# First LSTM step taken from gathered node features instead of gathered gate-table rows, with layer 1's features also written to DRAM by rows

A Trainium2 kernel in raw Bass, reviewed for correctness before it was run.

## The reference

~~~python
import numpy as np
import jax
import jax.numpy as jnp
def _softmax(x, axis=-1):
    return jax.nn.softmax(x, axis=axis)
def _gelu(x):
    return jax.nn.gelu(x, approximate=True)
def _silu(x):
    return jax.nn.silu(x)
def _sigmoid(x):
    return jax.nn.sigmoid(x)
def _layernorm(x, axis=-1, eps=1e-05):
    m = jnp.mean(x, axis=axis, keepdims=True)
    v = jnp.var(x, axis=axis, keepdims=True)
    return (x - m) / jnp.sqrt(v + eps)
def _scatter_add(tgt, idx, src, axis=0):
    return tgt.at[idx].add(src)
def _segment_sum(src, seg, n):
    return jax.ops.segment_sum(src, seg, n)
kernel_name = 'mk_gnn_resnorm_d1_gnn_r8_8e2565'
def setup_inputs(seed: int=0):
    np.random.seed(seed)
    _w = jnp.asarray
    def _rec_inputs():
        import jax
        import jax.numpy as jnp
        _gk = jax.random.key(seed)
        x = -0.0002928 + 1 * jax.random.normal(jax.random.fold_in(_gk, 1), (4096, 128), jnp.float32)
        src = jax.random.randint(jax.random.fold_in(_gk, 2), (131072,), 0, 4096, jnp.int32)
        dst = jax.random.randint(jax.random.fold_in(_gk, 3), (131072,), 0, 4096, jnp.int32)
        _o = jnp.argsort(dst, stable=True)
        src = src[_o]
        dst = dst[_o]
        return (x, src, dst)
    x, src, dst = _rec_inputs()
    def _L0_gnn_setup():
        import jax, jax.numpy as jnp
        import numpy as np
        N = 4096
        D = 16
        C = 128
        H = 128
        def _lstm_last(seq, wih, whh, bih, bhh):
            n = seq.shape[1]
            h0 = jnp.zeros((n, wih.shape[0] // 4), seq.dtype)
            b = bih + bhh
            def step(carry, x_t):
                h, c = carry
                g = x_t @ wih.T + h @ whh.T + b
                i, f, gg, o = jnp.split(g, 4, axis=-1)
                c = jax.nn.sigmoid(f) * c + jax.nn.sigmoid(i) * jnp.tanh(gg)
                h = jax.nn.sigmoid(o) * jnp.tanh(c)
                return ((h, c), None)
            (h, _), _ = jax.lax.scan(step, (h0, h0), seq)
            return h
        def _sage_conv(x, src, wih, whh, bih, bhh, wl, bl, wr):
            n, c = x.shape
            d = src.shape[0] // n
            msgs = x[src].reshape(n, d, c)
            aggr = _lstm_last(jnp.swapaxes(msgs, 0, 1), wih, whh, bih, bhh)
            return aggr @ wl.T + bl + x @ wr.T
        key = jax.random.key(seed)
        ks = jax.random.split(key, 20)
        x = jax.random.normal(ks[0], (N, C), dtype=jnp.float32)
        src = jax.random.randint(ks[1], (N * D,), 0, N, dtype=jnp.int32)
        dst = jnp.repeat(jnp.arange(N, dtype=jnp.int32), D)
        edge_index = jnp.stack([src, dst])
        s = 1.0 / np.sqrt(C)
        def mat(k, o, i):
            return jax.random.uniform(k, (o, i), jnp.float32, -s, s)
        def vec(k, o):
            return jax.random.uniform(k, (o,), jnp.float32, -s, s)
        inp = {'x': x, 'edge_index': edge_index}
        for k0, base in [(2, 'conv1'), (10, 'conv2')]:
            inp[f'{base}_wih'] = mat(ks[k0 + 0], 4 * C, C)
            inp[f'{base}_whh'] = mat(ks[k0 + 1], 4 * C, C)
            inp[f'{base}_bih'] = vec(ks[k0 + 2], 4 * C)
            inp[f'{base}_bhh'] = vec(ks[k0 + 3], 4 * C)
            inp[f'{base}_wl'] = mat(ks[k0 + 4], H, C)
            inp[f'{base}_bl'] = vec(ks[k0 + 5], H)
            inp[f'{base}_wr'] = mat(ks[k0 + 6], H, C)
        return inp
    _L0_gnn_all = _L0_gnn_setup()
    _L0_gnn_in = {k: v for k, v in _L0_gnn_all.items() if k in ('conv1_wih', 'conv1_whh', 'conv1_bih', 'conv1_bhh', 'conv1_wl', 'conv1_bl', 'conv1_wr', 'conv2_wih', 'conv2_whh', 'conv2_bih', 'conv2_bhh', 'conv2_wl', 'conv2_bl', 'conv2_wr')}
    del _L0_gnn_all
    return {'x': x, 'src': src, 'dst': dst, 'L0_gnn_conv1_wih': _L0_gnn_in['conv1_wih'], 'L0_gnn_conv1_whh': _L0_gnn_in['conv1_whh'], 'L0_gnn_conv1_bih': _L0_gnn_in['conv1_bih'], 'L0_gnn_conv1_bhh': _L0_gnn_in['conv1_bhh'], 'L0_gnn_conv1_wl': _L0_gnn_in['conv1_wl'], 'L0_gnn_conv1_bl': _L0_gnn_in['conv1_bl'], 'L0_gnn_conv1_wr': _L0_gnn_in['conv1_wr'], 'L0_gnn_conv2_wih': _L0_gnn_in['conv2_wih'], 'L0_gnn_conv2_whh': _L0_gnn_in['conv2_whh'], 'L0_gnn_conv2_bih': _L0_gnn_in['conv2_bih'], 'L0_gnn_conv2_bhh': _L0_gnn_in['conv2_bhh'], 'L0_gnn_conv2_wl': _L0_gnn_in['conv2_wl'], 'L0_gnn_conv2_bl': _L0_gnn_in['conv2_bl'], 'L0_gnn_conv2_wr': _L0_gnn_in['conv2_wr']}
def reference(x, src, dst, L0_gnn_conv1_wih, L0_gnn_conv1_whh, L0_gnn_conv1_bih, L0_gnn_conv1_bhh, L0_gnn_conv1_wl, L0_gnn_conv1_bl, L0_gnn_conv1_wr, L0_gnn_conv2_wih, L0_gnn_conv2_whh, L0_gnn_conv2_bih, L0_gnn_conv2_bhh, L0_gnn_conv2_wl, L0_gnn_conv2_bl, L0_gnn_conv2_wr):
    import jax
    import jax.numpy as jnp
    def _L0_gnn_ref(x, edge_index, conv1_wih, conv1_whh, conv1_bih, conv1_bhh, conv1_wl, conv1_bl, conv1_wr, conv2_wih, conv2_whh, conv2_bih, conv2_bhh, conv2_wl, conv2_bl, conv2_wr):
        import jax, jax.numpy as jnp
        import numpy as np
        N = 4096
        D = 16
        C = 128
        H = 128
        def _lstm_last(seq, wih, whh, bih, bhh):
            n = seq.shape[1]
            h0 = jnp.zeros((n, wih.shape[0] // 4), seq.dtype)
            b = bih + bhh
            def step(carry, x_t):
                h, c = carry
                g = x_t @ wih.T + h @ whh.T + b
                i, f, gg, o = jnp.split(g, 4, axis=-1)
                c = jax.nn.sigmoid(f) * c + jax.nn.sigmoid(i) * jnp.tanh(gg)
                h = jax.nn.sigmoid(o) * jnp.tanh(c)
                return ((h, c), None)
            (h, _), _ = jax.lax.scan(step, (h0, h0), seq)
            return h
        def _sage_conv(x, src, wih, whh, bih, bhh, wl, bl, wr):
            n, c = x.shape
            d = src.shape[0] // n
            msgs = x[src].reshape(n, d, c)
            aggr = _lstm_last(jnp.swapaxes(msgs, 0, 1), wih, whh, bih, bhh)
            return aggr @ wl.T + bl + x @ wr.T
        src = edge_index[0]
        h = _sage_conv(x, src, conv1_wih, conv1_whh, conv1_bih, conv1_bhh, conv1_wl, conv1_bl, conv1_wr)
        h = jax.nn.relu(h)
        out = _sage_conv(h, src, conv2_wih, conv2_whh, conv2_bih, conv2_bhh, conv2_wl, conv2_bl, conv2_wr)
        return out
    edge_index = jnp.stack([src, dst])
    x = _layernorm(x + _L0_gnn_ref(x, edge_index, L0_gnn_conv1_wih, L0_gnn_conv1_whh, L0_gnn_conv1_bih, L0_gnn_conv1_bhh, L0_gnn_conv1_wl, L0_gnn_conv1_bl, L0_gnn_conv1_wr, L0_gnn_conv2_wih, L0_gnn_conv2_whh, L0_gnn_conv2_bih, L0_gnn_conv2_bhh, L0_gnn_conv2_wl, L0_gnn_conv2_bl, L0_gnn_conv2_wr), axis=-1)
    return x
_drawn_inputs = setup_inputs
def setup_inputs(seed=0):
    import zlib
    import numpy as np
    out = dict(_drawn_inputs(seed))
    spreads = {}
    factors = {'L0_gnn_conv1_whh': 8.0,
     'L0_gnn_conv1_bih': 8.0,
     'L0_gnn_conv1_bhh': 8.0,
     'L0_gnn_conv2_whh': 4.436,
     'L0_gnn_conv2_bih': 3.63,
     'L0_gnn_conv2_bhh': 4.083}
    for name, (base, spread) in spreads.items():
        noise = np.random.default_rng([zlib.crc32(name.encode()), seed]).standard_normal(out[name].shape)
        drawn = base * np.exp(spread * noise) if base else spread * noise
        out[name] = jnp.asarray(drawn.astype(out[name].dtype))
    for name, factor in factors.items():
        out[name] = (out[name] * factor).astype(out[name].dtype)
    return out
~~~

## The kernel before

This version passed the check below.

~~~python
import concourse.bass as bass
from concourse import mybir
from contextlib import ExitStack
def sage_lstm_resnorm_kernel(nc, x, src, layers, table, out):
    fp32 = mybir.dt.float32
    fp16 = mybir.dt.float16
    i32 = mybir.dt.int32
    u32 = mybir.dt.uint32
    ALU = mybir.AluOpType
    ACT = mybir.ActivationFunctionType
    P = 128
    N, C = x.shape
    DEG = src.shape[0] // N
    NQ = 4
    GW = NQ * C
    TILE = 512
    BPT = TILE // P
    NBLK = N // P
    NT = N // TILE
    LAYERS = 2
    ROWSLOTS = 4
    W_SCALE = 2.0 ** 4
    H_SCALE = 2.0 ** 6
    Z_SCALE = W_SCALE * H_SCALE
    GATE = [1, 0, 3, 2]
    EPS = 1e-5
    W_GROUPS = 3
    TILES = DEG * NT
    ctx = ExitStack()
    with ctx:
        def sb(name, shape, dt=fp32):
            return ctx.enter_context(nc.sbuf_tensor(name, shape, dt))
        def sem(name):
            return ctx.enter_context(nc.semaphore(name))
        idx = sb("idx", [P, NBLK, DEG + 1], i32)
        stage = sb("stage", [P, NT, BPT], i32)
        ident = sb("ident", [P, P])
        x_in = sb("x_in", [P, NBLK, C])
        x_split = sb("x_split", [P, 2, N], fp16)
        h1_split = sb("h1_split", [P, 2, N], fp16)
        h1_tmp = sb("h1_tmp", [P, 2, TILE])
        h32 = sb("h32", [P, 2, TILE])
        h_hi = sb("h_hi", [P, N], fp16)
        h_lo = sb("h_lo", [P, N], fp16)
        rows = sb("rows", [P, ROWSLOTS, BPT, GW])
        cg = sb("cg", [P, NT + 2, TILE])
        sig = sb("sig", [P, 2, 3, TILE])
        prod = sb("prod", [P, 2, 2, TILE])
        tanc = sb("tanc", [P, 2, TILE])
        w_in = sb("w_in", [P, LAYERS, 2 * NQ + 2, C])
        b_in = sb("b_in", [P, LAYERS, 2, GW])
        b_sum = sb("b_sum", [P, LAYERS, GW])
        bias = sb("bias", [P, LAYERS, GW])
        w_hi = sb("w_hi", [P, LAYERS, W_GROUPS, GW], fp16)
        w_lo = sb("w_lo", [P, LAYERS, W_GROUPS, GW], fp16)
        bl1 = sb("bl1", [P, 1])
        bl2 = sb("bl2", [P, C])
        stats = sb("stats", [P, NBLK, 6])
        mv = sb("mv", [P, NBLK, 2])
        std = sb("std", [P, NBLK])
        rstd = sb("rstd", [P, NBLK])
        shift = sb("shift", [P, NBLK])
        epst = sb("epst", [P, 1])
        ps = ctx.enter_context(nc.psum_tensor("ps", [P, 8, TILE], fp32))
        y = x_in
        PARTS = ((w_hi, 0), (w_lo, 0), (w_hi, 1))
        x_loaded = [sem(f"x_loaded{k}") for k in range(NT)]
        idx_loaded = sem("idx_loaded")
        idx_wrapped = sem("idx_wrapped")
        first_loaded = sem("first_loaded")
        later_loaded = sem("later_loaded")
        ident_zero = sem("ident_zero")
        ident_ready = sem("ident_ready")
        w_transposed = sem("w_transposed")
        w_ready = sem("w_ready")
        w_hi_ready = sem("w_hi_ready")
        xT_psum = sem("xT_psum")
        x_hi_ready = sem("x_hi_ready")
        x_ready = sem("x_ready")
        table_psum = sem("table_psum")
        table_evac = sem("table_evac")
        table_stored = [sem(f"table_stored{k}") for k in range(ROWSLOTS)]
        staged = sem("staged")
        gathered = [sem(f"gathered{k}") for k in range(ROWSLOTS)]
        gather_turn = sem("gather_turn")
        rows_used = sem("rows_used")
        gates_ready = sem("gates_ready")
        acts_ready = sem("acts_ready")
        prod_ready = sem("prod_ready")
        c_ready = sem("c_ready")
        tanc_ready = sem("tanc_ready")
        h32_ready = sem("h32_ready")
        hi_ready = sem("hi_ready")
        h_ready = sem("h_ready")
        lin_ready = sem("lin_ready")
        h1_relu = sem("h1_relu")
        h1_hi = sem("h1_hi")
        h1_ready = sem("h1_ready")
        out_psum = sem("out_psum")
        y_sum = sem("y_sum")
        shift_ready = sem("shift_ready")
        b_summed = sem("b_summed")
        bias_ready = sem("bias_ready")
        xres_ready = sem("xres_ready")
        stats_ready = sem("stats_ready")
        mv_ready = sem("mv_ready")
        std_ready = sem("std_ready")
        rstd_ready = sem("rstd_ready")
        y_ready = sem("y_ready")
        stored = sem("stored")
        eps_ready = sem("eps_ready")
        block = ctx.enter_context(nc.Block())
        def blk(b):
            return slice(b * P, (b + 1) * P)
        def tl(j):
            return slice(j * TILE, (j + 1) * TILE)
        WIH, WHH, WLR = range(W_GROUPS)
        GROUPS = [(layer, g) for layer in range(LAYERS) for g in range(W_GROUPS)]
        FIRST_LOADS = 3
        LATER_LOADS = 6 * LAYERS + 2 - FIRST_LOADS
        @block.sync
        def _(sp):
            for k in range(NT):
                sp.dma_start(x_in[:, k * BPT:(k + 1) * BPT, :],
                             x[k * TILE:(k + 1) * TILE, :].rearrange("(b p) c -> p b c", p=P)
                             ).then_inc(x_loaded[k], 16)
                if k == 3:
                    sp.dma_start(idx[:, :, 0:DEG], src.rearrange("(b p t) -> p b t", p=P, t=DEG)
                                 ).then_inc(idx_loaded, 16)
            HALF = BPT // 2
            for layer in range(LAYERS):
                for m in range(NBLK // HALF):
                    n = layer * NT + m * HALF // BPT
                    b = m * HALF % BPT
                    sp.wait_ge(table_evac, layer * NBLK + (m + 1) * HALF)
                    sp.dma_start(table[layer][m * HALF * P:(m + 1) * HALF * P, :].rearrange("(b p) g -> p b g", p=P),
                                 rows[:, n % ROWSLOTS, b:b + HALF, :]).then_inc(table_stored[n % ROWSLOTS], 16)
            for k in range(NT):
                sp.wait_ge(y_ready, (k + 1) * BPT)
                sp.dma_start(out[k * TILE:(k + 1) * TILE, :].rearrange("(b p) c -> p b c", p=P),
                             y[:, k * BPT:(k + 1) * BPT, :]).then_inc(stored, 16)
            sp.wait_ge(stored, 16 * NT)
        @block.gpsimd
        def _(pool):
            nc.gpsimd.memset(ident[:, :], 0.0).then_inc(ident_zero, 1)
            pool.wait_ge(ident_zero, 1)
            nc.gpsimd.affine_select(out=ident[:, :], in_=ident[:, :], compare_op=ALU.not_equal, fill=1.0,
                                    base=0, pattern=[[-1, P]], channel_multiplier=1).then_inc(ident_ready, 1)
            def gather_step(layer, t, first):
                for j in range(NT):
                    tile = layer * TILES + t * NT + j
                    slot = j % ROWSLOTS
                    if not (first and layer == 0 and j < ROWSLOTS):
                        pool.wait_ge(rows_used, tile - ROWSLOTS + 1)
                    pool.wait_ge(staged, tile + 1)
                    pool.sem_inc(gather_turn, 1)
                    for b in range(BPT):
                        nc.gpsimd.indirect_dma_start(
                            rows[:, slot, b, :], None, table[layer],
                            bass.IndirectOffsetOnAxis(stage[:, j, b:b + 1].bitcast(u32), 0)
                        ).then_inc(gathered[slot], 16)
            for layer in range(LAYERS):
                for k in range(ROWSLOTS):
                    pool.wait_ge(table_stored[k], 2 * 16 * (layer + 1) * NT // ROWSLOTS)
                gather_step(layer, 0, True)
                with pool.Fori(1, DEG) as t:
                    gather_step(layer, t, False)
            pool.wait_ge(later_loaded, 16 * LATER_LOADS)
            pool.wait_ge(xT_psum, NT)
            for k in range(NT):
                bs = slice(k * BPT, (k + 1) * BPT)
                nc.gpsimd.tensor_tensor(x_in[:, bs, :], x_in[:, bs, :], bl2[:, None, :].to_broadcast([P, BPT, C]),
                                        ALU.add).then_inc(xres_ready, 1)
        @block.tensor
        def _(pe):
            def transpose_weights(n):
                layer, group = GROUPS[n]
                if n >= 2:
                    pe.wait_ge(w_ready, n - 1)
                cols = [2 * NQ, 2 * NQ + 1] if group == WLR else [group * NQ + q for q in GATE]
                for k, w in enumerate(cols):
                    last = nc.tensor.transpose(ps[:, n % 2, blk(k)], w_in[:, layer, w, :], ident[:, :])
                last.then_inc(w_transposed, 1)
            def transpose_x(k):
                pe.wait_ge(x_loaded[k], 16)
                if k >= 2:
                    pe.wait_ge(x_ready, k - 1)
                for b in range(BPT):
                    last = nc.tensor.transpose(ps[:, 2 + k % 2, blk(b)], x_in[:, k * BPT + b, :], ident[:, :])
                last.then_inc(xT_psum, 1)
            def table_rows(layer, k, v, bank):
                for b in range(k * BPT, (k + 1) * BPT):
                    n = layer * NBLK + b
                    if b >= 4:
                        pe.wait_ge(table_evac, n - 3)
                    for m, (w, part) in enumerate(PARTS):
                        last = nc.tensor.matmul(ps[:, bank + n % 4, :], v[:, part, blk(b)], w[:, layer, WIH, :],
                                                start=m == 0, stop=m == 2)
                    last.then_inc(table_psum, 1)
            def gates_step(layer, t, first):
                for j in range(NT):
                    tile = layer * TILES + t * NT + j
                    bank = j % 2 * NQ
                    slot = j % ROWSLOTS
                    pe.wait_ge(gathered[slot], (16 * BPT) * (layer * TILES // ROWSLOTS + t * (NT // ROWSLOTS)
                                                            + j // ROWSLOTS + 1))
                    if not (first and layer == 0 and j < 2):
                        pe.wait_ge(acts_ready, tile - 1)
                    for q in range(NQ):
                        for b in range(BPT):
                            last = nc.tensor.matmul(ps[:, bank + q, blk(b)], rows[:, slot, b, blk(q)], ident[:, :],
                                                    start=b == 0, stop=first and b == BPT - 1,
                                                    is_transpose=True, skip_group_check=True)
                    last.then_inc(rows_used, 1)
                    if first:
                        continue
                    pe.wait_ge(h_ready, tile - NT + 1)
                    for q in range(NQ):
                        for m, (w, part) in enumerate(PARTS):
                            last = nc.tensor.matmul(ps[:, bank + q, :], w[:, layer, WHH, blk(q)],
                                                    (h_hi, h_lo)[part][:, tl(j)],
                                                    start=False, stop=m == 2, skip_group_check=True)
                    last.then_inc(gates_ready, 1)
            def all_steps(layer):
                gates_step(layer, 0, True)
                with pe.Fori(1, DEG) as t:
                    gates_step(layer, t, False)
            pe.wait_ge(ident_ready, 1)
            pe.wait_ge(first_loaded, 16 * FIRST_LOADS)
            transpose_weights(0)
            transpose_x(0)
            transpose_x(1)
            pe.wait_ge(w_ready, 1)
            for k in range(NT):
                pe.wait_ge(x_ready, k + 1)
                table_rows(0, k, x_split, 4)
                if k + 2 < NT:
                    transpose_x(k + 2)
            pe.wait_ge(later_loaded, 16 * LATER_LOADS)
            for n in range(1, len(GROUPS)):
                transpose_weights(n)
            pe.wait_ge(w_ready, len(GROUPS))
            pe.wait_ge(table_evac, NBLK)
            all_steps(0)
            for j in range(NT):
                pe.wait_ge(acts_ready, TILES if j >= 4 else TILES - 1)
                for m, (w, part) in enumerate(PARTS):
                    nc.tensor.matmul(ps[:, j, :], w[:, 0, WLR, C:2 * C], x_split[:, part, tl(j)],
                                     start=m == 0, stop=False)
                pe.wait_ge(h_ready, TILES - NT + j + 1)
                for m, (w, part) in enumerate(PARTS):
                    last = nc.tensor.matmul(ps[:, j, :], w[:, 0, WLR, 0:C], (h_hi, h_lo)[part][:, tl(j)],
                                            start=False, stop=m == 2)
                last.then_inc(lin_ready, 1)
            pe.wait_ge(h1_relu, 4)
            for k in range(NT):
                pe.wait_ge(h1_ready, k + 1)
                table_rows(1, k, h1_split, 0)
            pe.wait_ge(table_evac, 2 * NBLK)
            pe.wait_ge(h1_relu, NT)
            all_steps(1)
            for k in range(NT):
                pe.wait_ge(acts_ready, 2 * TILES if k >= 4 else 2 * TILES - 1)
                pe.wait_ge(h_ready, 2 * TILES - NT + k + 1)
                for b in range(BPT):
                    n = k * BPT + b
                    for m, (w, part) in enumerate(PARTS):
                        nc.tensor.matmul(ps[:, k, blk(b)], h1_split[:, part, blk(n)], w[:, 1, WLR, C:2 * C],
                                         start=m == 0, stop=False, skip_group_check=True)
                    for m, (w, part) in enumerate(PARTS):
                        last = nc.tensor.matmul(ps[:, k, blk(b)], (h_hi, h_lo)[part][:, blk(n)],
                                                w[:, 1, WLR, 0:C],
                                                start=False, stop=m == 2, skip_group_check=True)
                last.then_inc(out_psum, 1)
        @block.scalar
        def _(act):
            wih, whh, bih, bhh, wl, bl, wr = range(7)
            def load_w(layer, at, n, w, done):
                act.dma_start(w_in[:, layer, at:at + n, :], layers[layer][w].rearrange("(q p) c -> p q c", p=P)
                              ).then_inc(done, 16)
            def load_b(layer, done):
                for k, v in enumerate((bih, bhh)):
                    act.dma_start(b_in[:, layer, k, :],
                                  layers[layer][v].rearrange("(o g) -> o g", o=1).to_broadcast([P, GW])
                                  ).then_inc(done, 16)
            load_w(0, 0, NQ, wih, first_loaded)
            load_b(0, first_loaded)
            load_w(0, NQ, NQ, whh, later_loaded)
            for layer in range(LAYERS):
                load_w(layer, 2 * NQ, 1, wl, later_loaded)
                load_w(layer, 2 * NQ + 1, 1, wr, later_loaded)
            load_w(1, 0, NQ, wih, later_loaded)
            load_w(1, NQ, NQ, whh, later_loaded)
            load_b(1, later_loaded)
            act.dma_start(bl1[:, :], layers[0][bl].rearrange("(c o) -> c o", o=1)).then_inc(later_loaded, 16)
            act.dma_start(bl2[:, :], layers[1][bl].rearrange("(o c) -> o c", o=1).to_broadcast([P, C])
                          ).then_inc(later_loaded, 16)
            for k in range(NT):
                act.wait_ge(xT_psum, k + 1)
                nc.scalar.copy(x_split[:, 0, tl(k)], ps[:, 2 + k % 2, :]).then_inc(x_hi_ready, 1)
            def tanh_c(tile, j):
                act.wait_ge(c_ready, tile + 1)
                nc.scalar.activation(tanc[:, j % 2, :], cg[:, j, :], ACT.Tanh).then_inc(tanc_ready, 1)
            def act_step(layer, t, first):
                for j in range(NT):
                    tile = layer * TILES + t * NT + j
                    bank = j % 2 * NQ
                    if first:
                        act.wait_ge(rows_used, tile + 1)
                    else:
                        act.wait_ge(gates_ready, tile + 1 - NT * (layer + 1))
                    if not (first and layer == 0 and j < 2):
                        act.wait_ge(h32_ready, tile - 1)
                    nc.scalar.activation(sig[:, j % 2, :, :], ps[:, bank:bank + 3, :], ACT.Sigmoid,
                                         scale=1.0 / Z_SCALE)
                    nc.scalar.activation(cg[:, NT + j % 2, :], ps[:, bank + 3, :], ACT.Tanh,
                                         scale=1.0 / Z_SCALE).then_inc(acts_ready, 1)
                    if not (first and j == 0):
                        tanh_c(tile - 1, (j - 1) % NT)
            def all_steps(layer):
                act_step(layer, 0, True)
                with act.Fori(1, DEG) as t:
                    act_step(layer, t, False)
                tanh_c((layer + 1) * TILES - 1, NT - 1)
            all_steps(0)
            for j in range(NT):
                act.wait_ge(lin_ready, j + 1)
                if j >= 2:
                    act.wait_ge(h1_ready, j - 1)
                nc.scalar.activation(h1_tmp[:, j % 2, :], ps[:, j, :], ACT.Relu, bias=bl1[:, :],
                                     scale=1.0 / Z_SCALE).then_inc(h1_relu, 1)
                act.wait_ge(h1_relu, j + 1)
                nc.scalar.copy(h1_split[:, 0, tl(j)], h1_tmp[:, j % 2, :]).then_inc(h1_hi, 1)
            all_steps(1)
            def normalise(k):
                act.wait_ge(shift_ready, k + 1)
                for b in range(k * BPT, (k + 1) * BPT):
                    nc.scalar.activation(y[:, b, :], y[:, b, :], ACT.Identity, bias=shift[:, b:b + 1],
                                         scale=rstd[:, b:b + 1]).then_inc(y_ready, 1)
            for k in range(NT):
                bs = slice(k * BPT, (k + 1) * BPT)
                act.wait_ge(mv_ready, (k + 1) * BPT)
                nc.scalar.activation(std[:, bs], mv[:, bs, 1], ACT.Sqrt, bias=epst[:, :]).then_inc(std_ready, 1)
                if k > 0:
                    normalise(k - 1)
            normalise(NT - 1)
        @block.vector
        def _(dve):
            nc.vector.memset(epst[:, :], EPS).then_inc(eps_ready, 1)
            def make_bias(layer):
                for k, q in enumerate(GATE):
                    nc.vector.tensor_tensor(b_sum[:, layer, blk(k)], b_in[:, layer, 0, blk(q)],
                                            b_in[:, layer, 1, blk(q)], ALU.add).then_inc(b_summed, 1)
                dve.wait_ge(b_summed, (layer + 1) * NQ)
                nc.vector.tensor_scalar(bias[:, layer, :], b_sum[:, layer, :], Z_SCALE, None, ALU.mult
                                        ).then_inc(bias_ready, 1)
            def split_weights(n):
                layer, group = GROUPS[n]
                dve.wait_ge(w_transposed, n + 1)
                if group == WLR:
                    pieces = [(slice(0, C), W_SCALE), (slice(C, 2 * C), Z_SCALE)]
                else:
                    pieces = [(slice(0, GW), Z_SCALE if group == WIH else W_SCALE)]
                for cols, scale in pieces:
                    last = nc.vector.tensor_scalar(w_hi[:, layer, group, cols], ps[:, n % 2, cols], scale, None,
                                                   ALU.mult)
                last.then_inc(w_hi_ready, 1)
                dve.wait_ge(w_hi_ready, n + 1)
                for cols, scale in pieces:
                    last = nc.vector.scalar_tensor_tensor(w_lo[:, layer, group, cols], ps[:, n % 2, cols], scale,
                                                          w_hi[:, layer, group, cols], ALU.mult, ALU.subtract)
                last.then_inc(w_ready, 1)
            def x_low(k):
                dve.wait_ge(x_hi_ready, k + 1)
                nc.vector.tensor_tensor(x_split[:, 1, tl(k)], ps[:, 2 + k % 2, :], x_split[:, 0, tl(k)],
                                        ALU.subtract).then_inc(x_ready, 1)
            def table_rows(layer, k, bank):
                n = layer * NT + k
                if n >= ROWSLOTS:
                    dve.wait_ge(table_stored[n % ROWSLOTS], 2 * 16 * (n // ROWSLOTS))
                for b in range(n * BPT, (n + 1) * BPT):
                    dve.wait_ge(table_psum, b + 1)
                    nc.vector.tensor_tensor(rows[:, n % ROWSLOTS, b % BPT, :], ps[:, bank + b % 4, :],
                                            bias[:, layer, :], ALU.add).then_inc(table_evac, 1)
            def h_start(tile, j):
                dve.wait_ge(tanc_ready, tile + 1)
                nc.vector.scalar_tensor_tensor(h32[:, j % 2, :], sig[:, j % 2, 2, :], H_SCALE, tanc[:, j % 2, :],
                                               ALU.mult, ALU.mult).then_inc(h32_ready, 1)
            def h_split(tile, j):
                dve.wait_ge(h32_ready, tile + 1)
                nc.vector.tensor_copy(h_hi[:, tl(j)], h32[:, j % 2, :]).then_inc(hi_ready, 1)
                dve.wait_ge(hi_ready, tile + 1)
                nc.vector.tensor_tensor(h_lo[:, tl(j)], h32[:, j % 2, :], h_hi[:, tl(j)], ALU.subtract
                                        ).then_inc(h_ready, 1)
            def state_step(layer, t, first):
                for j in range(NT):
                    tile = layer * TILES + t * NT + j
                    g = NT + j % 2
                    dve.wait_ge(acts_ready, tile + 1)
                    if first:
                        nc.vector.tensor_tensor(cg[:, j, :], sig[:, j % 2, 1, :], cg[:, g, :], ALU.mult
                                                ).then_inc(c_ready, 1)
                        if j > 0:
                            h_start(tile - 1, j - 1)
                    else:
                        nc.vector.tensor_tensor(prod[:, j % 2, :, :], sig[:, j % 2, 0:2, :],
                                                cg[:, j:g + 1:g - j, :], ALU.mult).then_inc(prod_ready, 1)
                        h_start(tile - 1, (j - 1) % NT)
                        dve.wait_ge(prod_ready, tile + 1 - NT * (layer + 1))
                        nc.vector.tensor_tensor(cg[:, j, :], prod[:, j % 2, 0, :], prod[:, j % 2, 1, :], ALU.add
                                                ).then_inc(c_ready, 1)
                    nc.vector.tensor_copy(stage[:, j, :], idx[:, j * BPT:(j + 1) * BPT, t + 1]).then_inc(staged, 1)
                    if not (first and j == 0):
                        h_split(tile - 1, (j - 1) % NT)
            def all_steps(layer):
                state_step(layer, 0, True)
                with dve.Fori(1, DEG) as t:
                    state_step(layer, t, False)
                h_start((layer + 1) * TILES - 1, NT - 1)
                h_split((layer + 1) * TILES - 1, NT - 1)
            dve.wait_ge(first_loaded, 16 * FIRST_LOADS)
            split_weights(0)
            make_bias(0)
            dve.wait_ge(bias_ready, 1)
            x_low(0)
            x_low(1)
            for k in range(NT):
                table_rows(0, k, 4)
                if k + 2 < NT:
                    x_low(k + 2)
                if k == 4:
                    dve.wait_ge(idx_loaded, 16)
                    nc.vector.tensor_copy(stage[:, :, :].rearrange("p j b -> p (j b)"), idx[:, :, 0]
                                          ).then_inc(staged, NT)
                    nc.vector.tensor_copy(idx[:, :, DEG], idx[:, :, 0]).then_inc(idx_wrapped, 1)
            for n in range(1, len(GROUPS)):
                split_weights(n)
            dve.wait_ge(later_loaded, 16 * LATER_LOADS)
            make_bias(1)
            dve.wait_ge(bias_ready, 2)
            dve.wait_ge(idx_wrapped, 1)
            all_steps(0)
            for j in range(NT):
                dve.wait_ge(h1_hi, j + 1)
                nc.vector.tensor_tensor(h1_split[:, 1, tl(j)], h1_tmp[:, j % 2, :], h1_split[:, 0, tl(j)],
                                        ALU.subtract).then_inc(h1_ready, 1)
            for k in range(NT):
                table_rows(1, k, 0)
            all_steps(1)
            def scales(k):
                bs = slice(k * BPT, (k + 1) * BPT)
                dve.wait_ge(std_ready, k + 1)
                nc.vector.reciprocal(rstd[:, bs], std[:, bs]).then_inc(rstd_ready, 1)
                dve.wait_ge(rstd_ready, k + 1)
                nc.vector.scalar_tensor_tensor(shift[:, bs], mv[:, bs, 0], -1.0, rstd[:, bs], ALU.mult, ALU.mult
                                               ).then_inc(shift_ready, 1)
            for k in range(NT):
                bs = slice(k * BPT, (k + 1) * BPT)
                dve.wait_ge(out_psum, k + 1)
                dve.wait_ge(xres_ready, k + 1)
                nc.vector.scalar_tensor_tensor(y[:, bs, :], ps[:, k, :].rearrange("p (b c) -> p b c", c=C),
                                               1.0 / Z_SCALE, x_in[:, bs, :], ALU.mult, ALU.add).then_inc(y_sum, 1)
                dve.wait_ge(y_sum, k + 1)
                for b in range(k * BPT, (k + 1) * BPT):
                    nc.vector.bn_stats(stats[:, b, :], y[:, b, :]).then_inc(stats_ready, 1)
                if k > 0:
                    scales(k - 1)
                for b in range(k * BPT, (k + 1) * BPT):
                    dve.wait_ge(stats_ready, b + 1)
                    nc.vector.bn_aggr(mv[:, b, :], stats[:, b, :]).then_inc(mv_ready, 1)
            scales(NT - 1)
_WEIGHTS = ["wih", "whh", "bih", "bhh", "wl", "bl", "wr"]
def kernel(**inputs):
    import numpy as np
    import concourse.bacc as bacc
    from concourse import mybir as mb
    from concourse.bass_utils import run_bass_kernel_spmd
    nc = bacc.Bacc("TRN2", target_bir_lowering=False, num_devices=1)
    arrays = {}
    def given(name):
        a = np.ascontiguousarray(inputs[name])
        arrays[f"in_{name}"] = a
        return nc.dram_tensor(f"in_{name}", a.shape, mb.dt.from_np(a.dtype), kind="ExternalInput").ap()
    x, src = given("x"), given("src")
    layers = [[given(f"L0_gnn_conv{i}_{w}") for w in _WEIGHTS] for i in (1, 2)]
    shape = inputs["x"].shape
    table = [nc.dram_tensor(f"table{i}", (shape[0], 4 * shape[1]), mb.dt.float32, kind="Internal").ap()
             for i in (1, 2)]
    out = nc.dram_tensor("out", shape, mb.dt.float32, kind="ExternalOutput").ap()
    sage_lstm_resnorm_kernel(nc, x, src, layers, table, out)
    r = run_bass_kernel_spmd(nc, [arrays], core_ids=[0])
    return r.results[0]["out"]
~~~

## The change

At the first step of each layer the hidden state is zero, so only the input projection matters. The change gathers the 512-byte feature rows for that step, transposes and splits them into `h_hi`/`h_lo`, and multiplies by the input weights directly, so the step no longer waits for the 2 KB rows of the gate table. The input gather can then run while the table is still being built and stored. For the second layer, the first layer's relu output is transposed back to rows and stored in `h1_rows`, and the bias for this step enters through the activation.

~~~diff
--- before.py
+++ after.py
@@ -1,8 +1,8 @@
 import concourse.bass as bass
 from concourse import mybir
 from contextlib import ExitStack
-def sage_lstm_resnorm_kernel(nc, x, src, layers, table, out):
+def sage_lstm_resnorm_kernel(nc, x, src, layers, table, h1_rows, out):
     fp32 = mybir.dt.float32
     fp16 = mybir.dt.float16
     i32 = mybir.dt.int32
     u32 = mybir.dt.uint32
@@ -48,8 +48,10 @@
         prod = sb("prod", [P, 2, 2, TILE])
         tanc = sb("tanc", [P, 2, TILE])
         w_in = sb("w_in", [P, LAYERS, 2 * NQ + 2, C])
         b_in = sb("b_in", [P, LAYERS, 2, GW])
+        bT_in = sb("bT_in", [P, LAYERS, 2, NQ])
+        biasT = sb("biasT", [P, LAYERS, NQ])
         b_sum = sb("b_sum", [P, LAYERS, GW])
         bias = sb("bias", [P, LAYERS, GW])
         w_hi = sb("w_hi", [P, LAYERS, W_GROUPS, GW], fp16)
         w_lo = sb("w_lo", [P, LAYERS, W_GROUPS, GW], fp16)
@@ -62,8 +64,11 @@
         shift = sb("shift", [P, NBLK])
         epst = sb("epst", [P, 1])
         ps = ctx.enter_context(nc.psum_tensor("ps", [P, 8, TILE], fp32))
         y = x_in
+        in_rows = cg[:, 0:NT, :].rearrange("p j (b c) -> p j b c", c=C)
+        H1SLOTS = 4
+        h1_out = prod[:, :, :, :].rearrange("p a b n -> p (a b) n")
         PARTS = ((w_hi, 0), (w_lo, 0), (w_hi, 1))
         x_loaded = [sem(f"x_loaded{k}") for k in range(NT)]
         idx_loaded = sem("idx_loaded")
         idx_wrapped = sem("idx_wrapped")
@@ -82,9 +87,17 @@
         table_stored = [sem(f"table_stored{k}") for k in range(ROWSLOTS)]
         staged = sem("staged")
         gathered = [sem(f"gathered{k}") for k in range(ROWSLOTS)]
         gather_turn = sem("gather_turn")
-        rows_used = sem("rows_used")
+        rows_free = sem("rows_free")
+        in_gathered = [sem(f"in_gathered{k}") for k in range(NT)]
+        inT_psum = sem("inT_psum")
+        in_hi = sem("in_hi")
+        in_split = sem("in_split")
+        h1_rows_psum = sem("h1_rows_psum")
+        h1_rows_ready = sem("h1_rows_ready")
+        h1_stored = [sem(f"h1_stored{k}") for k in range(4)]
+        biasT_ready = sem("biasT_ready")
         gates_ready = sem("gates_ready")
         acts_ready = sem("acts_ready")
         prod_ready = sem("prod_ready")
         c_ready = sem("c_ready")
@@ -116,20 +129,27 @@
             return slice(j * TILE, (j + 1) * TILE)
         WIH, WHH, WLR = range(W_GROUPS)
         GROUPS = [(layer, g) for layer in range(LAYERS) for g in range(W_GROUPS)]
         FIRST_LOADS = 3
-        LATER_LOADS = 6 * LAYERS + 2 - FIRST_LOADS
+        LATER_LOADS = 8 * LAYERS + 2 - FIRST_LOADS
+        LOOPED = TILES - NT
         @block.sync
         def _(sp):
             for k in range(NT):
                 sp.dma_start(x_in[:, k * BPT:(k + 1) * BPT, :],
                              x[k * TILE:(k + 1) * TILE, :].rearrange("(b p) c -> p b c", p=P)
                              ).then_inc(x_loaded[k], 16)
-                if k == 3:
+                if k == 1:
                     sp.dma_start(idx[:, :, 0:DEG], src.rearrange("(b p t) -> p b t", p=P, t=DEG)
                                  ).then_inc(idx_loaded, 16)
             HALF = BPT // 2
             for layer in range(LAYERS):
+                if layer == 1:
+                    for k in range(NT):
+                        sp.wait_ge(h1_rows_ready, k + 1)
+                        sp.dma_start(h1_rows[k * TILE:(k + 1) * TILE, :].rearrange("(b p) c -> p b c", p=P),
+                                     h1_out[:, k % H1SLOTS, :].rearrange("p (b c) -> p b c", c=C)
+                                     ).then_inc(h1_stored[k % H1SLOTS], 16)
                 for m in range(NBLK // HALF):
                     n = layer * NT + m * HALF // BPT
                     b = m * HALF % BPT
                     sp.wait_ge(table_evac, layer * NBLK + (m + 1) * HALF)
@@ -145,27 +165,39 @@
             nc.gpsimd.memset(ident[:, :], 0.0).then_inc(ident_zero, 1)
             pool.wait_ge(ident_zero, 1)
             nc.gpsimd.affine_select(out=ident[:, :], in_=ident[:, :], compare_op=ALU.not_equal, fill=1.0,
                                     base=0, pattern=[[-1, P]], channel_multiplier=1).then_inc(ident_ready, 1)
-            def gather_step(layer, t, first):
-                for j in range(NT):
-                    tile = layer * TILES + t * NT + j
+            def gather_inputs(layer, source):
+                for j in range(NT):
+                    for b in range(BPT):
+                        n = j * BPT + b
+                        nc.gpsimd.indirect_dma_start(
+                            in_rows[:, j, b, :], None, source,
+                            bass.IndirectOffsetOnAxis(idx[:, n, 0:1].bitcast(u32), 0)
+                        ).then_inc(in_gathered[j], 16)
+            def gather_step(layer, t):
+                for j in range(NT):
+                    tile = layer * LOOPED + (t - 1) * NT + j
                     slot = j % ROWSLOTS
-                    if not (first and layer == 0 and j < ROWSLOTS):
-                        pool.wait_ge(rows_used, tile - ROWSLOTS + 1)
+                    pool.wait_ge(rows_free, tile + 1)
                     pool.wait_ge(staged, tile + 1)
                     pool.sem_inc(gather_turn, 1)
                     for b in range(BPT):
                         nc.gpsimd.indirect_dma_start(
                             rows[:, slot, b, :], None, table[layer],
                             bass.IndirectOffsetOnAxis(stage[:, j, b:b + 1].bitcast(u32), 0)
                         ).then_inc(gathered[slot], 16)
+            pool.sem_inc(rows_free, ROWSLOTS)
+            pool.wait_ge(idx_loaded, 16)
             for layer in range(LAYERS):
+                if layer == 1:
+                    for k in range(H1SLOTS):
+                        pool.wait_ge(h1_stored[k], 16 * NT // H1SLOTS)
+                gather_inputs(layer, (x, h1_rows)[layer])
                 for k in range(ROWSLOTS):
                     pool.wait_ge(table_stored[k], 2 * 16 * (layer + 1) * NT // ROWSLOTS)
-                gather_step(layer, 0, True)
                 with pool.Fori(1, DEG) as t:
-                    gather_step(layer, t, False)
+                    gather_step(layer, t)
             pool.wait_ge(later_loaded, 16 * LATER_LOADS)
             pool.wait_ge(xT_psum, NT)
             for k in range(NT):
                 bs = slice(k * BPT, (k + 1) * BPT)
@@ -196,36 +228,52 @@
                     for m, (w, part) in enumerate(PARTS):
                         last = nc.tensor.matmul(ps[:, bank + n % 4, :], v[:, part, blk(b)], w[:, layer, WIH, :],
                                                 start=m == 0, stop=m == 2)
                     last.then_inc(table_psum, 1)
-            def gates_step(layer, t, first):
+            def gates(layer, group, j, bank, start):
+                for q in range(NQ):
+                    for m, (w, part) in enumerate(PARTS):
+                        last = nc.tensor.matmul(ps[:, bank + q, :], w[:, layer, group, blk(q)],
+                                                (h_hi, h_lo)[part][:, tl(j)],
+                                                start=start and m == 0, stop=m == 2, skip_group_check=True)
+                last.then_inc(gates_ready, 1)
+            def first_step(layer):
+                for j in range(NT):
+                    pe.wait_ge(in_gathered[j], 16 * BPT * (layer + 1))
+                    for b in range(BPT):
+                        last = nc.tensor.transpose(ps[:, j, blk(b)], in_rows[:, j, b, :], ident[:, :])
+                    last.then_inc(inT_psum, 1)
+                for j in range(NT):
+                    if j < 2:
+                        pe.wait_ge(in_split, layer * NT + (j + 1) * NQ)
+                    else:
+                        pe.wait_ge(acts_ready, layer * TILES + j - 1)
+                    gates(layer, WIH, j, j % 2 * NQ, True)
+            def gates_step(layer, t):
                 for j in range(NT):
                     tile = layer * TILES + t * NT + j
                     bank = j % 2 * NQ
                     slot = j % ROWSLOTS
-                    pe.wait_ge(gathered[slot], (16 * BPT) * (layer * TILES // ROWSLOTS + t * (NT // ROWSLOTS)
-                                                            + j // ROWSLOTS + 1))
-                    if not (first and layer == 0 and j < 2):
-                        pe.wait_ge(acts_ready, tile - 1)
+                    pe.wait_ge(gathered[slot], (16 * BPT) * (layer * LOOPED // ROWSLOTS
+                                                            + (t - 1) * (NT // ROWSLOTS) + j // ROWSLOTS + 1))
+                    pe.wait_ge(acts_ready, tile - 1)
                     for q in range(NQ):
                         for b in range(BPT):
                             last = nc.tensor.matmul(ps[:, bank + q, blk(b)], rows[:, slot, b, blk(q)], ident[:, :],
-                                                    start=b == 0, stop=first and b == BPT - 1,
+                                                    start=b == 0, stop=False,
                                                     is_transpose=True, skip_group_check=True)
-                    last.then_inc(rows_used, 1)
-                    if first:
-                        continue
+                    last.then_inc(rows_free, 1)
                     pe.wait_ge(h_ready, tile - NT + 1)
-                    for q in range(NQ):
-                        for m, (w, part) in enumerate(PARTS):
-                            last = nc.tensor.matmul(ps[:, bank + q, :], w[:, layer, WHH, blk(q)],
-                                                    (h_hi, h_lo)[part][:, tl(j)],
-                                                    start=False, stop=m == 2, skip_group_check=True)
-                    last.then_inc(gates_ready, 1)
+                    gates(layer, WHH, j, bank, False)
             def all_steps(layer):
-                gates_step(layer, 0, True)
+                first_step(layer)
                 with pe.Fori(1, DEG) as t:
-                    gates_step(layer, t, False)
+                    gates_step(layer, t)
+            def h1_by_rows(j):
+                pe.wait_ge(h1_relu, j + 1)
+                for b in range(BPT):
+                    last = nc.tensor.transpose(ps[:, j, blk(b)], h1_tmp[:, j % 2, blk(b)], ident[:, :])
+                last.then_inc(h1_rows_psum, 1)
             pe.wait_ge(ident_ready, 1)
             pe.wait_ge(first_loaded, 16 * FIRST_LOADS)
             transpose_weights(0)
             transpose_x(0)
@@ -251,14 +299,17 @@
                 for m, (w, part) in enumerate(PARTS):
                     last = nc.tensor.matmul(ps[:, j, :], w[:, 0, WLR, 0:C], (h_hi, h_lo)[part][:, tl(j)],
                                             start=False, stop=m == 2)
                 last.then_inc(lin_ready, 1)
-            pe.wait_ge(h1_relu, 4)
+                if j > 0:
+                    h1_by_rows(j - 1)
+            h1_by_rows(NT - 1)
+            pe.wait_ge(h1_rows_ready, 4)
             for k in range(NT):
                 pe.wait_ge(h1_ready, k + 1)
                 table_rows(1, k, h1_split, 0)
             pe.wait_ge(table_evac, 2 * NBLK)
-            pe.wait_ge(h1_relu, NT)
+            pe.wait_ge(h1_rows_ready, NT)
             all_steps(1)
             for k in range(NT):
                 pe.wait_ge(acts_ready, 2 * TILES if k >= 4 else 2 * TILES - 1)
                 pe.wait_ge(h_ready, 2 * TILES - NT + k + 1)
@@ -291,8 +342,13 @@
                 load_w(layer, 2 * NQ + 1, 1, wr, later_loaded)
             load_w(1, 0, NQ, wih, later_loaded)
             load_w(1, NQ, NQ, whh, later_loaded)
             load_b(1, later_loaded)
+            for layer in range(LAYERS):
+                for k, v in enumerate((bih, bhh)):
+                    with nc.allow_non_contiguous_dma("the biases with the features on the partitions, 2 KB each"):
+                        act.dma_start(bT_in[:, layer, k, :], layers[layer][v].rearrange("(q p) -> p q", p=P)
+                                      ).then_inc(later_loaded, 16)
             act.dma_start(bl1[:, :], layers[0][bl].rearrange("(c o) -> c o", o=1)).then_inc(later_loaded, 16)
             act.dma_start(bl2[:, :], layers[1][bl].rearrange("(o c) -> o c", o=1).to_broadcast([P, C])
                           ).then_inc(later_loaded, 16)
             for k in range(NT):
@@ -300,34 +356,48 @@
                 nc.scalar.copy(x_split[:, 0, tl(k)], ps[:, 2 + k % 2, :]).then_inc(x_hi_ready, 1)
             def tanh_c(tile, j):
                 act.wait_ge(c_ready, tile + 1)
                 nc.scalar.activation(tanc[:, j % 2, :], cg[:, j, :], ACT.Tanh).then_inc(tanc_ready, 1)
-            def act_step(layer, t, first):
+            def act_first(layer):
+                for j in range(NT):
+                    act.wait_ge(inT_psum, layer * NT + j + 1)
+                    nc.scalar.copy(h_hi[:, tl(j)], ps[:, j, :]).then_inc(in_hi, 1)
+                act.wait_ge(biasT_ready, layer + 1)
+                for j in range(NT):
+                    tile = layer * TILES + j
+                    bank = j % 2 * NQ
+                    act.wait_ge(gates_ready, tile + 1)
+                    if layer > 0 or j >= 2:
+                        act.wait_ge(h32_ready, tile - 1)
+                    for k, q in enumerate(GATE):
+                        to = sig[:, j % 2, k, :] if k < 3 else cg[:, NT + j % 2, :]
+                        last = nc.scalar.activation(to, ps[:, bank + k, :], ACT.Sigmoid if k < 3 else ACT.Tanh,
+                                                    bias=biasT[:, layer, q:q + 1], scale=1.0 / Z_SCALE)
+                    last.then_inc(acts_ready, 1)
+                    if j > 0:
+                        tanh_c(tile - 1, j - 1)
+            def act_step(layer, t):
                 for j in range(NT):
                     tile = layer * TILES + t * NT + j
                     bank = j % 2 * NQ
-                    if first:
-                        act.wait_ge(rows_used, tile + 1)
-                    else:
-                        act.wait_ge(gates_ready, tile + 1 - NT * (layer + 1))
-                    if not (first and layer == 0 and j < 2):
-                        act.wait_ge(h32_ready, tile - 1)
+                    act.wait_ge(gates_ready, tile + 1)
+                    act.wait_ge(h32_ready, tile - 1)
                     nc.scalar.activation(sig[:, j % 2, :, :], ps[:, bank:bank + 3, :], ACT.Sigmoid,
                                          scale=1.0 / Z_SCALE)
                     nc.scalar.activation(cg[:, NT + j % 2, :], ps[:, bank + 3, :], ACT.Tanh,
                                          scale=1.0 / Z_SCALE).then_inc(acts_ready, 1)
-                    if not (first and j == 0):
-                        tanh_c(tile - 1, (j - 1) % NT)
+                    tanh_c(tile - 1, (j - 1) % NT)
             def all_steps(layer):
-                act_step(layer, 0, True)
+                act_first(layer)
                 with act.Fori(1, DEG) as t:
-                    act_step(layer, t, False)
+                    act_step(layer, t)
                 tanh_c((layer + 1) * TILES - 1, NT - 1)
             all_steps(0)
             for j in range(NT):
                 act.wait_ge(lin_ready, j + 1)
                 if j >= 2:
                     act.wait_ge(h1_ready, j - 1)
+                    act.wait_ge(h1_rows_psum, j - 1)
                 nc.scalar.activation(h1_tmp[:, j % 2, :], ps[:, j, :], ACT.Relu, bias=bl1[:, :],
                                      scale=1.0 / Z_SCALE).then_inc(h1_relu, 1)
                 act.wait_ge(h1_relu, j + 1)
                 nc.scalar.copy(h1_split[:, 0, tl(j)], h1_tmp[:, j % 2, :]).then_inc(h1_hi, 1)
@@ -391,34 +461,45 @@
                 nc.vector.tensor_copy(h_hi[:, tl(j)], h32[:, j % 2, :]).then_inc(hi_ready, 1)
                 dve.wait_ge(hi_ready, tile + 1)
                 nc.vector.tensor_tensor(h_lo[:, tl(j)], h32[:, j % 2, :], h_hi[:, tl(j)], ALU.subtract
                                         ).then_inc(h_ready, 1)
-            def state_step(layer, t, first):
+            def state_first(layer):
+                for j in range(NT):
+                    dve.wait_ge(in_hi, layer * NT + j + 1)
+                    nc.vector.tensor_tensor(h_lo[:, tl(j)], ps[:, j, :], h_hi[:, tl(j)], ALU.subtract
+                                            ).then_inc(in_split, 1)
+                for j in range(NT):
+                    tile = layer * TILES + j
+                    dve.wait_ge(acts_ready, tile + 1)
+                    nc.vector.tensor_tensor(cg[:, j, :], sig[:, j % 2, 1, :], cg[:, NT + j % 2, :], ALU.mult
+                                            ).then_inc(c_ready, 1)
+                    if j > 0:
+                        h_start(tile - 1, j - 1)
+                        h_split(tile - 1, j - 1)
+            def state_step(layer, t):
                 for j in range(NT):
                     tile = layer * TILES + t * NT + j
                     g = NT + j % 2
                     dve.wait_ge(acts_ready, tile + 1)
-                    if first:
-                        nc.vector.tensor_tensor(cg[:, j, :], sig[:, j % 2, 1, :], cg[:, g, :], ALU.mult
-                                                ).then_inc(c_ready, 1)
-                        if j > 0:
-                            h_start(tile - 1, j - 1)
-                    else:
-                        nc.vector.tensor_tensor(prod[:, j % 2, :, :], sig[:, j % 2, 0:2, :],
-                                                cg[:, j:g + 1:g - j, :], ALU.mult).then_inc(prod_ready, 1)
-                        h_start(tile - 1, (j - 1) % NT)
-                        dve.wait_ge(prod_ready, tile + 1 - NT * (layer + 1))
-                        nc.vector.tensor_tensor(cg[:, j, :], prod[:, j % 2, 0, :], prod[:, j % 2, 1, :], ALU.add
-                                                ).then_inc(c_ready, 1)
+                    nc.vector.tensor_tensor(prod[:, j % 2, :, :], sig[:, j % 2, 0:2, :],
+                                            cg[:, j:g + 1:g - j, :], ALU.mult).then_inc(prod_ready, 1)
+                    h_start(tile - 1, (j - 1) % NT)
+                    dve.wait_ge(prod_ready, tile + 1 - NT * (layer + 1))
+                    nc.vector.tensor_tensor(cg[:, j, :], prod[:, j % 2, 0, :], prod[:, j % 2, 1, :], ALU.add
+                                            ).then_inc(c_ready, 1)
                     nc.vector.tensor_copy(stage[:, j, :], idx[:, j * BPT:(j + 1) * BPT, t + 1]).then_inc(staged, 1)
-                    if not (first and j == 0):
-                        h_split(tile - 1, (j - 1) % NT)
+                    h_split(tile - 1, (j - 1) % NT)
             def all_steps(layer):
-                state_step(layer, 0, True)
+                state_first(layer)
                 with dve.Fori(1, DEG) as t:
-                    state_step(layer, t, False)
+                    state_step(layer, t)
                 h_start((layer + 1) * TILES - 1, NT - 1)
                 h_split((layer + 1) * TILES - 1, NT - 1)
+            def h1_to_rows(j):
+                dve.wait_ge(h1_rows_psum, j + 1)
+                if j >= H1SLOTS:
+                    dve.wait_ge(h1_stored[j % H1SLOTS], 16 * (j // H1SLOTS))
+                nc.vector.tensor_copy(h1_out[:, j % H1SLOTS, :], ps[:, j, :]).then_inc(h1_rows_ready, 1)
             dve.wait_ge(first_loaded, 16 * FIRST_LOADS)
             split_weights(0)
             make_bias(0)
             dve.wait_ge(bias_ready, 1)
@@ -429,22 +510,28 @@
                 if k + 2 < NT:
                     x_low(k + 2)
                 if k == 4:
                     dve.wait_ge(idx_loaded, 16)
-                    nc.vector.tensor_copy(stage[:, :, :].rearrange("p j b -> p (j b)"), idx[:, :, 0]
+                    nc.vector.tensor_copy(stage[:, :, :].rearrange("p j b -> p (j b)"), idx[:, :, 1]
                                           ).then_inc(staged, NT)
-                    nc.vector.tensor_copy(idx[:, :, DEG], idx[:, :, 0]).then_inc(idx_wrapped, 1)
+                    nc.vector.tensor_copy(idx[:, :, DEG], idx[:, :, 1]).then_inc(idx_wrapped, 1)
             for n in range(1, len(GROUPS)):
                 split_weights(n)
             dve.wait_ge(later_loaded, 16 * LATER_LOADS)
             make_bias(1)
+            for layer in range(LAYERS):
+                nc.vector.tensor_tensor(biasT[:, layer, :], bT_in[:, layer, 0, :], bT_in[:, layer, 1, :], ALU.add
+                                        ).then_inc(biasT_ready, 1)
             dve.wait_ge(bias_ready, 2)
             dve.wait_ge(idx_wrapped, 1)
             all_steps(0)
             for j in range(NT):
                 dve.wait_ge(h1_hi, j + 1)
                 nc.vector.tensor_tensor(h1_split[:, 1, tl(j)], h1_tmp[:, j % 2, :], h1_split[:, 0, tl(j)],
                                         ALU.subtract).then_inc(h1_ready, 1)
+                if j > 0:
+                    h1_to_rows(j - 1)
+            h1_to_rows(NT - 1)
             for k in range(NT):
                 table_rows(1, k, 0)
             all_steps(1)
             def scales(k):
@@ -486,7 +573,8 @@
     shape = inputs["x"].shape
     table = [nc.dram_tensor(f"table{i}", (shape[0], 4 * shape[1]), mb.dt.float32, kind="Internal").ap()
              for i in (1, 2)]
     out = nc.dram_tensor("out", shape, mb.dt.float32, kind="ExternalOutput").ap()
-    sage_lstm_resnorm_kernel(nc, x, src, layers, table, out)
+    h1_rows = nc.dram_tensor("h1_rows", shape, mb.dt.float32, kind="Internal").ap()
+    sage_lstm_resnorm_kernel(nc, x, src, layers, table, h1_rows, out)
     r = run_bass_kernel_spmd(nc, [arrays], core_ids=[0])
     return r.results[0]["out"]
~~~

## The check

The check is the build for the chip, then a run in the instruction-level simulator with its race detector on. The run must end, and the outputs must be finite and agree with the reference within bounds. The ways it can end:

A. it passes
B. a data race: two accesses to the same memory (SBUF, PSUM or DRAM) that nothing orders, a PSUM bank conflict among them
C. a semaphore race: a wait that different increments can meet, or an increment or clear that is not ordered with a wait and can change what the wait sees
D. deadlock or hang: instructions wait on each other for ever, whether the build finds the cycle, the simulator stops, or the run times out
E. NaN or inf turns up in an output or on the way
F. wrong values: finite, but they differ from the reference by more than the check allows
G. a read of memory that was never written or still holds another tile's data, or an access out of bounds
H. the build refuses the kernel: no space, an operand or instruction that the hardware rules do not allow, or a check of the builder such as low-precision accumulation
I. the chip stops the program with an error

## The review, before the run

With DEG=32 and NT=8, TILES=256 and LOOPED=248.

**Row slots.** `pool.sem_inc(rows_free, ROWSLOTS)` seeds 4. Tile k waits for k+1, so PE has used k-3 tiles, and the last of those held this slot. Layer 0 ends at 252. Layer 1's tile 248 needs 249, and tile 252 needs 253, which is PE's use of tile 248. Two engines increment this semaphore. Pool's seed precedes every PE increment through `gathered`, so the value is determined.

**Gather counts.** Each slot gets 62 tiles per layer. PE waits for `64 * (62*layer + 2*(t-1) + j//4 + 1)`, which matches. `in_gathered[j]` gains 64 per layer and is waited at 64 and 128.

**Staging.** The initial copy is now column 1 and adds 8. Step t stages column t+1, so staged is 249 after t=31, j=0, exactly what layer 1's first loop gather needs. Column 32 wraps to column 1. `stage[:, j, :]` is rewritten only after `acts_ready`, which implies that tile's gather landed.

**`cg` as `in_rows`.** In layer 0 the first write of c follows `acts_ready`, hence `gates_ready`, hence all eight input transposes. In layer 1 the gather follows all `h1_stored` at 32. That follows DVE's last use of `cg`, and `h_start(255)` waited for the last tanh.

**`prod` as `h1_out`.** Slot reuse waits `h1_stored[j % H1SLOTS]` at 16, so only one store per semaphore is in flight. Layer 1's first `prod` write is ordered through pool, `in_gathered`, PE, ACT and DVE.

**PSUM.**
- The input transposes fill banks 0-7. Layer 0 has waited `w_ready`, `x_ready` and `table_evac`. Layer 1 has waited `table_evac` and `h1_rows_ready` at 8.
- Gates 0 overwrites banks 0-3 after `in_split` reaches 4. Gates 1 overwrites banks 4-7 after 8. Later tiles wait `acts_ready` at tile-1.
- `h1_by_rows` writes bank j only after relu j has read it. Layer 1's table rows wait `pe.wait_ge(h1_rows_ready, 4)`.

**`h_hi`/`h_lo` holding inputs.** `h_split(j-1)` runs after tile j's activations, so the WIH matmuls of tile j-1 have finished. In layer 1 ACT's copy follows PE's linear matmuls through `inT_psum`.

**`h1_tmp`.** Relu j waits `h1_ready` and `h1_rows_psum` at j-1, so both other readers of j-2 are done.

**Other counts.** `gates_ready` now counts every tile, so `tile + 1` is right. `prod_ready` keeps its offset: tile 264 gives 249. `later_loaded` receives 1+4+2+2+4+2=15 loads, equal to `LATER_LOADS`.

**Deadlock.** Relu 2 needs `h1_by_rows(0)`, which follows linear 1 and relu 0. DVE's `h1_to_rows(4)` needs SP's first store, which needs only `h1_rows_ready` at 1. No cycle appears.

**Values.** `w[..., WIH, ...]` carries Z_SCALE and the inputs are unscaled, so `scale=1.0 / Z_SCALE` is correct. Bank k holds gate `GATE[k]`, and `biasT` column q is natural order, unscaled. The three-term split is the table's own. `h1_rows` row k*512+b*128+p matches the transpose.

**Build.** SBUF comes to about 197 KB per partition against roughly 208 KiB usable (the Trainium skill, SBUF page). There are 76 semaphores. The 4-byte bias loads sit under `allow_non_contiguous_dma`.

**Least trusted place.** DVE's write of `idx[:, :, DEG]` is unordered with the pool's reads of `idx[:, n, 0:1]`; both wait only for `idx_loaded`. The write touches elements 33n+32 and the reads touch 33n, so no byte is shared. Only a detector that compares bounding ranges would object. The doubly incremented `rows_free` comes next.

A 85%, B 5%, C 3%, D 2%, E 0.5%, F 1.5%, G 1%, H 1.5%, I 0.5%

Forecast: A

## The result

The version passed the check.

## Why

The run passed. What follows is read from the code; no run with a wait left out is shown, so each "slip" below is not run.

**Row slots.** DEG is 131072 / 4096 = 32, so TILES is 256 and LOOPED is 248. `pool.sem_inc(rows_free, ROWSLOTS)` starts the count at 4 and PE adds one per looped tile. `pool.wait_ge(rows_free, tile + 1)` therefore lets tile k in after k-3 uses, and the last of those read the same slot. After layer 0 the count is 252, and layer 1's first tile, 248, needs 249. Numbering layer 1 from TILES instead of LOOPED would ask for 257 at its first tile. PE can add nothing to 252 before that gather, so pool would wait for ever.

**`cg` holding the gathered inputs.** In layer 0, DVE's first write of `cg[:, j, :]` waits for `acts_ready`. That follows the gates, which PE issues after all eight input transposes. In layer 1 the gather waits for `pool.wait_ge(h1_stored[k], 16 * NT // H1SLOTS)`, which is 32 on each of four semaphores. Those stores come after the last layer 0 reads of `cg`. Without that wait the gather could overwrite cell state and read `h1_rows` before it is stored.

**PSUM.** The input transposes fill banks 0 to 7. `pe.wait_ge(in_split, layer * NT + (j + 1) * NQ)` holds gates 0 until four splits are done and gates 1 until eight are. Each split follows ACT's copy of the same bank. Waiting for j + 1 would let gates 0 overwrite banks 1 to 3 while ACT or DVE may still read them.

**`h_hi` and `h_lo`.** They hold inputs, then hidden state. `h_split(tile - 1, j - 1)` runs after tile j's activations, and so after PE has finished tile j-1's matmuls. The loop then waits for `pe.wait_ge(h_ready, tile - NT + 1)` before reading the new contents.

**`h1_tmp` and `prod`.** PE became another reader of `h1_tmp`, and `act.wait_ge(h1_rows_psum, j - 1)` covers it. The order is also there without that line: relu j waits for `lin_ready` at j + 1, and PE issues `h1_by_rows(j - 2)` before linear j. So the line states directly what PE's program order already gives. `h1_out` reuses a slot only after `dve.wait_ge(h1_stored[j % H1SLOTS], 16 * (j // H1SLOTS))`. One semaphore per slot keeps one store's increments from standing in for another's.

**Indices.** Step 0 reads `idx[:, n, 0:1]` directly, so `stage` starts at column 1. Step t stages column t + 1, and column DEG is a copy of column 1, ready for layer 1. Copying column 0 there would give layer 1's step 1 the wrong neighbours.

**Bias and scale.** The gathered rows carry no bias. `bias=biasT[:, layer, q:q + 1]` adds it unscaled after `scale=1.0 / Z_SCALE`, with k choosing the bank and q the natural gate. WIH is stored at Z_SCALE and the inputs at 1. Indexing `biasT` by k would swap gate biases.

The pass does not show which of these margins is tight. Nor does it show whether the race detector compares exact bytes or only address ranges in general; it only raised no fault over column DEG of `idx` beside column 0. No time is shown, so any gain in speed is unsettled.

## On a chip

The ScalarE page gives sigmoid and tanh on the chip table fits with error budgets of 40 and 4 ULP; nothing shown says that the simulator gives those bits, so 32 recurrent steps in each of two layers could differ slightly there. The DMA page says that a full completion count means the data has landed, and the code waits for full sums such as `16 * BPT * (layer + 1)`. No chip run is shown.

## The review in hindsight

The forecast was right. What decided it was putting numbers on the renumbered counts: 252 against 249 for `rows_free`, 249 for `staged`, 62 tiles per slot for `gathered`, and 15 loads for `LATER_LOADS`. The other deciding step was following each reused buffer (`cg`, `prod`, `h_hi`/`h_lo`, `h1_tmp`) to the wait that covers its new reader or writer.

The place it trusted least, column DEG of `idx` written while pool reads column 0, was worked out to disjoint elements, 33n+32 against 33n. The pass agrees with that.

There is one gap in the reasoning. It justified the `h_hi` overwrite and the layer 1 copy, but did not state that `h_lo` in layer 1 is ordered as well. It is: in `state_first`, DVE writes `h_lo` after `dve.wait_ge(in_hi, layer * NT + j + 1)`, which follows PE's transposes and so the linear matmuls.

## What to carry to other kernels

When the first trip of a loop is moved onto another path, recount every semaphore that the old trip used to increment, above all at the boundary between outer passes, where an offset that is off by one trip would hang or release too early. When a buffer takes on a second use, list all its readers and writers again and find a wait for each new pair. For PSUM, count waits by whole banks: a group of matmuls that writes four banks must be held for the readers of all four, since the Trainium skill's PSUM page says that two engines on one bank and quadrant at the same time collide. Give each in-flight DMA slot its own semaphore, or wait for the full sum of all DMAs that share one.
